# A change to a kernel

A Trainium2 kernel in raw Bass. Each change is traced through the code before it is run; then its result is given, and at the end why.

## The inputs

The reference program's inputs, by name, type and shape:

~~~text
x: float32 [4, 1024, 1024]
ctx_1024: float32 [4, 1024, 512]
L0_attn_w_qkv: float32 [1024, 3072]
L0_attn_w_out: float32 [1024, 1024]
L0_xattn_Wq: float32 [128, 512]
L0_xattn_bq: float32 [128]
L0_xattn_Wk: float32 [128, 512]
L0_xattn_bk: float32 [128]
L0_ffn_select_weight: float32 [8, 1024, 8]
L0_ffn_select_mean_diff: float32 [8, 1024]
L0_ffn_imp_center: float32 [8]
L0_ffn_imp_slope: float32 [8]
L0_ffn_lora_update: float32 [8, 1024, 8]
L0_ffn_lora_degen: float32 [8, 1024, 8]
L0_ffn_bias_w: float32 [8, 1024]
L0_ffn_debias_w: float32 [8, 1024]
~~~

## The kernel

This version passes the check below. Parts that the changes do not touch are left out, as marked.

~~~python
from contextlib import ExitStack
import concourse.bass as bass
from concourse import mybir
F32 = mybir.dt.float32
F32R = mybir.dt.float32r
BF16 = mybir.dt.bfloat16
ALU = mybir.AluOpType
ACT = mybir.ActivationFunctionType
AX_X = mybir.AxisListType.X
P = 128
BATCH, SEQ, DM = 4, 1024, 1024
HEADS, HD = 16, 64
PAIRS = HEADS // 2
TB = SEQ // P
KC = DM // P
CTX, CD = 512, 128
CC = CTX // P
EXPERTS, SEL, LOW = 8, 8, 8
FW = EXPERTS * SEL + EXPERTS * LOW + EXPERTS
GK = EXPERTS * LOW + EXPERTS
HALF = 512
EPS = 1e-5
NEG = -1e10
PARTS = 4
A, B = 0, 1
def attention_order(last):
    parts = [("proj", t, h, k) for t in range(3) for h in range(2) for k in range(PARTS)]
    order = []
    def scores(j, *blocks):
        order.extend(("scores", j, qb) for qb in blocks)
    def project():
        if not last:
            order.append(parts.pop(0))
            if order[-1] == ("proj", 1, 1, PARTS - 1):
                order.append(("stack", "next"))
    for qb in range(4):
        scores(A, qb)
        project()
        if qb == 1:
            order.append(("stack", B))
    order.append(("vturn", A))
    steps = [(j, g, kb) for j in (A, B) for g in range(2) for kb in range(4 * g + 4)]
    between = {0: (A, 4, 5), 1: (A, 6), 2: (A, 7), 4: (B, 0), 5: (B, 1), 6: (B, 2), 7: (B, 3),
               12: (B, 4, 5), 13: (B, 6), 14: (B, 7)}
    for n, step in enumerate(steps):
        order.append(("turn", *step))
        if n in between:
            scores(*between[n])
        if n == 9:
            order.append(("vturn", B))
        if n not in (0, 5, 9, 12):
            project()
        if n >= 1:
            order.append(("mix", *steps[n - 1]))
    order.append(("mix", *steps[-1]))
    assert last or not parts
    return order
def decoder_layer(nc, x, w_qkv, w_out, ctx_t, w_ctx, b_ctx, w_ffn, v_ffn, w_up, center, slope, out):
    es = ExitStack()
    with es:
        def sem(name):
            return es.enter_context(nc.semaphore(name))
        def sb(stack, name, shape, dt=F32):
            return stack.enter_context(nc.sbuf_tensor(name, shape, dt))
        ident = sb(es, "ident", [P, P])
        ident_bf = sb(es, "ident_bf", [P, P], BF16)
        mask_bf = sb(es, "mask_bf", [P, P], BF16)
        ffn_hi = sb(es, "ffn_hi", [P, KC, FW], F32R)
        ffn_lo = sb(es, "ffn_lo", [P, KC, FW], F32R)
        up_hi = sb(es, "up_hi", [GK, DM], F32R)
        up_lo = sb(es, "up_lo", [GK, DM], F32R)
        ffn_c = sb(es, "ffn_c", [P, FW])
        center_b = sb(es, "center_b", [P, EXPERTS])
        slope_b = sb(es, "slope_b", [P, EXPERTS])
        rank = sb(es, "rank", [P, EXPERTS])
        neg_half = sb(es, "neg_half", [P, 1])
        bias_c = sb(es, "bias_c", [P, 2])
        otx = sb(es, "otx", [P, TB, KC, P])
        w_raw = sb(es, "w_raw", [P, 2, CC, P])
        w_hi = sb(es, "w_hi", [P, 3, CC, P], F32R)
        w_lo = sb(es, "w_lo", [P, 3, CC, P], F32R)
        bn = sb(es, "bn", [P, 2, 2, 6])
        mv = sb(es, "mv", [P, 2, 2])
        veps = sb(es, "veps", [P, 2])
        rstd = sb(es, "rstd", [P, 2])
        low = sb(es, "low", [P, 2 * HEADS])
        den = sb(es, "den", [P, 2 * HEADS])
        rden = sb(es, "rden", [P, 2 * HEADS])
        with ExitStack() as s0:
            ffn_raw = sb(s0, "ffn_raw", [P, KC, FW])
            vec_raw = sb(s0, "vec_raw", [P, KC, 2 * EXPERTS])
            ffn_prod = sb(s0, "ffn_prod", [P, KC, FW])
            up_raw = sb(s0, "up_raw", [GK, DM])
            ones = sb(s0, "ones", [P, P])
        with ExitStack() as s1:
            xt_hi = sb(s1, "xt_hi", [P, KC, SEQ], F32R)
            xt_lo = sb(s1, "xt_lo", [P, KC, SEQ], F32R)
            with ExitStack() as s2:
                x_in = sb(s2, "x_in", [P, 2, DM])
                xn = sb(s2, "xn", [P, 2, DM])
            qkv = sb(s1, "qkv", [P, 3, SEQ])
            q_st = [sb(s1, f"q_st{j}", [P, SEQ], F32R) for j in range(2)]
            k_hi = [sb(s1, f"k_hi{j}", [P, SEQ], F32R) for j in range(2)]
            k_lo = [sb(s1, f"k_lo{j}", [P, SEQ], F32R) for j in range(2)]
            v_st = [sb(s1, f"v_st{j}", [P, TB, 2 * HD], F32R) for j in range(2)]
            probs = sb(s1, "probs", [P, TB * (TB + 1) // 2 * P])
            pt_hi = sb(s1, "pt_hi", [P, 2, HALF], F32R)
            pt_lo = sb(s1, "pt_lo", [P, 2, HALF], F32R)
            o_lo = sb(s1, "o_lo", [HD, HALF])
        with ExitStack() as s3:
            wo_hi = sb(s3, "wo_hi", [P, KC, DM], F32R)
            wo_lo = sb(s3, "wo_lo", [P, KC, DM], F32R)
            wo_raw = sb(s3, "wo_raw", [P, 2, DM])
            o_hi = sb(s3, "o_hi", [P, 2, KC, P], F32R)
            o_rest = sb(s3, "o_rest", [P, 2, KC, P], F32R)
            x_res = sb(s3, "x_res", [P, 2, DM])
        with ExitStack() as s4:
            at_hi = sb(s4, "at_hi", [P, KC, DM], F32R)
            at_lo = sb(s4, "at_lo", [P, KC, DM], F32R)
            with ExitStack() as s5:
                wc_raw = sb(s5, "wc_raw", [P, 2, CC, CD])
                wc_hi = sb(s5, "wc_hi", [P, 2, CC, CD], F32R)
                wc_lo = sb(s5, "wc_lo", [P, 2, CC, CD], F32R)
                ctx_raw = sb(s5, "ctx_raw", [P, CC, HALF])
                ctx_hi = sb(s5, "ctx_hi", [P, CC, HALF], F32R)
                ctx_lo = sb(s5, "ctx_lo", [P, CC, HALF], F32R)
                qk_hi = sb(s5, "qk_hi", [P, 2, SEQ], F32R)
                qk_lo = sb(s5, "qk_lo", [P, 2, SEQ], F32R)
                c_probs = sb(s5, "c_probs", [P, 2, SEQ])
            with ExitStack() as s6:
                xn2 = sb(s6, "xn2", [P, DM])
                xn3 = sb(s6, "xn3", [P, DM])
                t2_hi = sb(s6, "t2_hi", [P, KC, P], F32R)
                t2_lo = sb(s6, "t2_lo", [P, KC, P], F32R)
                t3_hi = sb(s6, "t3_hi", [P, KC, P], F32R)
                t3_lo = sb(s6, "t3_lo", [P, KC, P], F32R)
                sel_u = sb(s6, "sel_u", [P, EXPERTS * SEL])
                sel_sq = sb(s6, "sel_sq", [P, EXPERTS * SEL])
                g8 = sb(s6, "g8", [P, 12, EXPERTS])
                g1 = sb(s6, "g1", [P, 8])
                low_h = sb(s6, "low_h", [P, GK])
                lt_hi = sb(s6, "lt_hi", [GK, P], F32R)
                lt_lo = sb(s6, "lt_lo", [GK, P], F32R)
        ps_s = [es.enter_context(nc.psum_tensor(f"ps_s{i}", [P, DM], F32)) for i in range(2)]
        ps_t = [es.enter_context(nc.psum_tensor(f"ps_t{i}", [P, HALF], F32)) for i in range(2)]
        ps_o = es.enter_context(nc.psum_tensor("ps_o", [P, HALF], F32))
        ps_p = es.enter_context(nc.psum_tensor("ps_p", [P, HALF], F32))
        phase_done = sem("phase_done")
        passed = sem("passed")
        PHASES = 5
        setup_in, setup_cst, setup_prod, setup_mm, setup_split = (
            sem(n) for n in ("setup_in", "setup_cst", "setup_prod", "setup_mm", "setup_split"))
        ln_in = [sem(f"ln_in{s}") for s in range(2)]
        ln_bn, ln_mv, ln_ve, ln_rs, ln_xn, ln_turn, ln_hi, ln_lo = (
            sem(n) for n in ("ln_bn", "ln_mv", "ln_ve", "ln_rs", "ln_xn", "ln_turn", "ln_hi", "ln_lo"))
        w_in = [sem(f"w_in{s}") for s in range(2)]
        w_hi_ok, w_split, part_ok, proj_out = (sem(n) for n in ("w_hi_ok", "w_split", "part_ok", "proj_out"))
        q_hi_ok, k_hi_ok, k_lo_ok, stack_ok = (sem(n) for n in ("q_hi_ok", "k_hi_ok", "k_lo_ok", "stack_ok"))
        scores_ok, low_ok, exp_ok, rden_ok, norm_ok = (
            sem(n) for n in ("scores_ok", "low_ok", "exp_ok", "rden_ok", "norm_ok"))
        turn_ok, hi_ok, lo_ok, mix_ok, o_lo_ok, o_ok = (
            sem(n) for n in ("turn_ok", "hi_ok", "lo_ok", "mix_ok", "o_lo_ok", "o_ok"))
        wo_in = [sem(f"wo_in{s}") for s in range(2)]
        wo_hi_ok, wo_ok, st_hi, st_ok, out_mm, x1_ok = (
            sem(n) for n in ("wo_hi_ok", "wo_ok", "st_hi", "st_ok", "out_mm", "x1_ok"))
        xr_in = [sem(f"xr_in{s}") for s in range(2)]
        c_win, c_in, c_whi, c_wok, c_hi, c_split, c_mm, c_qhi, c_qk = (
            sem(n) for n in ("c_win", "c_in", "c_whi", "c_wok", "c_hi", "c_split", "c_mm", "c_qhi", "c_qk"))
        e_mm, e_mx, e_neg, e_exp, e_rd, e_norm, e_turn, e_hi, e_lo = (
            sem(n) for n in ("e_mm", "e_mx", "e_neg", "e_exp", "e_rd", "e_norm", "e_turn", "e_hi", "e_lo"))
        t_bn, t_mv, t_ve, t_rs, t_xn2, t_xn3 = (sem(n) for n in ("t_bn", "t_mv", "t_ve", "t_rs", "t_xn2", "t_xn3"))
        t_turn, t_hi, t_lo, xm_ok, x2_ok = (sem(n) for n in ("t_turn", "t_hi", "t_lo", "xm_ok", "x2_ok"))
        f_mm, f_step, f_e, f_z, f_w, f_x, f_g, l_turn, l_hi, l_ok, u_mm, y_ok, y_out = (
            sem(n) for n in ("f_mm", "f_step", "f_e", "f_z", "f_w", "f_x", "f_g", "l_turn", "l_hi", "l_ok", "u_mm", "y_ok", "y_out"))
        C_EXP, C_LO, C_TURN, C_MIX, C_O, C_PROJ, C_SCORES, C_PART, C_SPLIT = 2, 2, 26, 24, 1, 1, 16, 8, 2
        C_LN_TURN, C_LN, C_OUT, C_ONE = 4, 2, 2, 1
        body, tail_body = attention_order(False), attention_order(True)
        TURNS = sum(e[0] in ("turn", "vturn") for e in body)
        MIXES = sum(e[0] == "mix" for e in body)
        TURNS_B = PAIRS * TURNS
        PROJ = 6 * PARTS
        assert TURNS % 2 == 0 and C_TURN == TURNS and C_MIX == MIXES
        def numbered(order, kinds):
            n, at = 0, {}
            for e in order:
                if e[0] in kinds:
                    at[e] = n
                    n += 1
            return at
        body_turns, body_mixes = numbered(body, ("turn", "vturn")), numbered(body, ("mix",))
        assert numbered(tail_body, ("turn", "vturn")) == body_turns
        assert numbered(tail_body, ("mix",)) == body_mixes
        prev_last_turn = {g: body_turns[("turn", B, g, 4 * g + 3)] for g in range(2)}
        def off(qb):
            return qb * (qb + 1) // 2 * P
        def cols(g, kb):
            return max(kb - 4 * g, 0) * P
        def opposite(j):
            return slice(HD * (1 - j), HD * (1 - j) + HD)
        def own(j):
            return slice(HD * j, HD * j + HD)
        def f(ap):
            return ap.bitcast(F32)
        def alone(eng):
            eng.sem_inc(passed, 1)
        def end_phase(eng, b, k):
            alone(eng)
            eng.drain().then_inc(phase_done, 1)
            eng.wait_ge(phase_done, b * (5 * PHASES) + 5 * (k + 2))
            alone(eng)
        def end_setup(eng):
            eng.drain().then_inc(phase_done, 1)
            eng.wait_ge(phase_done, 5)
        def turns4(ps, half):
            return ps[:, :].rearrange("p (k t) -> p k t", k=4)
        def turn_base(b, i, k):
            base = b * (4 * TB)
            if isinstance(i, int):
                if k == 0:
                    return base + (0 if i == 0 else 2 if i == 1 else 4 * i - 2)
                return base + (4 * i + 4 if i < TB - 1 else 4 * TB - 2)
            return base + i * 4 - 2 if k == 0 else base + i * 4 + 4
        def norm_base(b, i, k):
            base = b * (2 * TB)
            if k == 0:
                return base + (0 if isinstance(i, int) and i == 0 else i * 2 - 1)
            return base + (2 * TB - 1 if isinstance(i, int) and i == TB - 1 else i * 2 + 2)
        with nc.Block() as block:
# ... lines 229 to 282 left out
            def _(pe):
                def split_mm(ps, lhs, rhs, n, steps, start, stop):
                    for k in steps:
                        (lh, ll), (rh, rl) = lhs(k), rhs(k)
                        pe.matmul(ps, lh, rh, start=start and k == steps[0], stop=False)
                        pe.matmul(ps, lh, rl, start=False, stop=False)
                        mm = pe.matmul(ps, ll, rh, start=False, stop=stop and k == steps[-1])
                    return mm
# ... lines 291 to 296 left out
                def project(b, pair, t, h, k):
                    n = b * PAIRS + pair
                    piece = k * 2 // PARTS
                    if k == 0:
                        pe.wait_ge(proj_out, n * 6 + 2 * t + h + C_PROJ)
                    if h == 0 and k * 2 % PARTS == 0:
                        pe.wait_ge(w_split, n * 6 + 2 * t + piece + 1 + C_SPLIT)
                    slot = (2 * t + piece) % 3
                    split_mm(ps_p[:, :],
                             lambda c: (w_hi[:, slot, c - CC * piece, :], w_lo[:, slot, c - CC * piece, :]),
                             lambda c: (xt_hi[:, c, h * HALF:(h + 1) * HALF], xt_lo[:, c, h * HALF:(h + 1) * HALF]),
                             HALF, list(range(KC // PARTS * k, KC // PARTS * (k + 1))), k == 0,
                             k == PARTS - 1).then_inc(part_ok, 1)
                def turn_values(b, pair, j, turn, bank):
                    pe.wait_ge(lo_ok, turn + C_LO - 1)
                    pe.wait_ge(proj_out, (b * PAIRS + pair) * 6 + 6 + C_PROJ)
                    alone(pe)
                    for kb in range(TB):
                        mm = pe.transpose(bank[:, kb * HD:(kb + 1) * HD],
                                          qkv[own(j), 2, kb * P:(kb + 1) * P], ident[own(j), own(j)])
                    mm.then_inc(turn_ok, 1)
                def attend(b, hp, order):
                    n = b * PAIRS + hp
                    t0 = b * TURNS_B + hp * TURNS
                    for e in order:
                        if e[0] == "scores":
                            _, j, qb = e
                            i, w = 8 * j + qb, (qb + 1) * P
                            pe.wait_ge(exp_ok, n * 16 + i + C_EXP - 1)
                            if qb == 0:
                                pe.wait_ge(stack_ok, n * 2 + j + 1)
                            q = q_st[j][:, qb * P:(qb + 1) * P]
                            for c in range(0, w, HALF):
                                d = min(c + HALF, w)
                                o = ps_s[qb % 2][:, c:d]
                                pe.matmul(o, q, k_hi[j][:, c:d], start=True, stop=False)
                                pe.matmul(o, q, k_lo[j][:, c:d], start=False, stop=True)
                            mm = pe.matmul(ps_s[qb % 2][:, w - P:w], ident_bf[:, :], mask_bf[:, :],
                                           start=False, stop=True, skip_group_check=True)
                            mm.then_inc(scores_ok, 1)
                        elif e[0] == "turn":
                            _, j, g, kb = e
                            pe.wait_ge(lo_ok, t0 + body_turns[e] + C_LO - 1)
                            if kb == 0:
                                pe.wait_ge(norm_ok, n * 16 + 8 * j + 4 * g + 4)
                            for qb in range(max(4 * g, kb), 4 * g + 4):
                                mm = pe.transpose(ps_t[body_turns[e] % 2][:, (qb - 4 * g) * P:(qb - 4 * g + 1) * P],
                                                  probs[:, off(qb) + kb * P:off(qb) + (kb + 1) * P], ident[:, :])
                            mm.then_inc(turn_ok, 1)
                        elif e[0] == "mix":
# ... lines 347 to 368 left out
                with pe.Fori(0, BATCH) as b:
# ... lines 370 to 409 left out
                    def energy(mb):
                        if mb >= 2:
                            pe.wait_ge(e_exp, b * TB + mb - 1)
                        q = slice(mb * P, (mb + 1) * P)
                        for h in range(2):
                            r = slice(h * HALF, (h + 1) * HALF)
                            mm = split_mm(ps_s[mb % 2][:, r], lambda c: (qk_hi[:, 0, q], qk_lo[:, 0, q]),
                                          lambda c: (qk_hi[:, 1, r], qk_lo[:, 1, r]), HALF, [0], True, True)
                        mm.then_inc(e_mm, 1)
                    def turn_energy(mb):
                        pe.wait_ge(e_norm, b * TB + mb + 1)
                        for h in range(2):
                            if mb >= 1:
                                pe.wait_ge(e_lo, b * (2 * TB) + 2 * mb + h - 1)
                            for c in range(4):
                                mm = pe.transpose(ps_t[h][:, c * P:(c + 1) * P],
                                                  c_probs[:, mb % 2, (4 * h + c) * P:(4 * h + c + 1) * P], ident[:, :])
                            mm.then_inc(e_turn, 1)
# ... lines 428 to 433 left out
                    def turn_block(i, k, src, ready):
                        pe.wait_ge(ready, b * TB + i + 1)
                        for h in range(2):
                            pe.wait_ge(t_lo, turn_base(b, i, k) + h + 1)
                            for c in range(4):
                                mm = pe.transpose(ps_t[h][:, c * P:(c + 1) * P],
                                                  src[:, (4 * h + c) * P:(4 * h + c + 1) * P], ident[:, :])
                            mm.then_inc(t_turn, 1)
                    def cross(i, h):
                        if h == 0:
                            pe.wait_ge(t_lo, turn_base(b, i, 0) + 2 + 2)
                            pe.wait_ge(x2_ok, b * TB + i + 1)
                        r = slice(h * HALF, (h + 1) * HALF)
                        mm = split_mm(ps_s[0][:, r], lambda c: (t2_hi[:, c, :], t2_lo[:, c, :]),
                                      lambda c: (at_hi[:, c, r], at_lo[:, c, r]), HALF, list(range(KC)), True, True)
                        mm.then_inc(xm_ok, 1)
                    def select(i):
                        pe.wait_ge(t_lo, turn_base(b, i, 1) + 2 + 2)
                        pe.wait_ge(f_g, b * TB + i + 1)
                        split_mm(ps_p[:, 0:FW], lambda c: (t3_hi[:, c, :], t3_lo[:, c, :]),
                                 lambda c: (ffn_hi[:, c, :], ffn_lo[:, c, :]), FW, list(range(KC)),
                                 True, True).then_inc(f_mm, 1)
                    def turn_low(i):
                        pe.wait_ge(f_g, b * TB + i + 1 + 1)
                        pe.wait_ge(l_ok, b * TB + i + 1)
                        pe.transpose(ps_o[0:GK, 0:P], low_h[:, :], ident[:, :]).then_inc(l_turn, 1)
                    def expand(i):
                        pe.wait_ge(l_ok, b * TB + i + 1 + 1)
                        pe.wait_ge(y_ok, b * TB + i + 1)
                        for h in range(2):
                            r = slice(h * HALF, (h + 1) * HALF)
                            mm = split_mm(ps_s[1][:, r], lambda c: (lt_hi[:, :], lt_lo[:, :]),
                                          lambda c: (up_hi[:, r], up_lo[:, r]), HALF, [0], True, True)
                        mm.then_inc(u_mm, 1)
                    def tail_block(i, first, second, lastone):
                        cross(i, 0)
                        if not first and not second:
                            turn_low(i - 2)
                        if not first:
                            turn_block(i - 1, 1, xn3, t_xn3)
                        if not first and not second:
                            expand(i - 2)
                        cross(i, 1)
                        if not lastone:
                            turn_block(i + 1, 0, xn2, t_xn2)
                        if not first:
                            select(i - 1)
                    turn_block(0, 0, xn2, t_xn2)
# ... lines 482 to 494 left out
            def _(act):
# ... lines 496 to 498 left out
                def project(b, pair, t, h, k, reuse):
                    if k < PARTS - 1:
                        return
                    n = b * PAIRS + pair
                    act.wait_ge(part_ok, n * PROJ + (2 * t + h + 1) * PARTS + C_PART)
                    if reuse is not None:
                        if t < 2:
                            act.wait_ge(stack_ok, n * 2)
                        else:
                            act.wait_ge(turn_ok, reuse + 1 + C_TURN)
                    act.activation(qkv[:, t, h * HALF:(h + 1) * HALF], ps_p[:, :], ACT.Copy,
                                   scale=-(HD ** -0.5) if t == 0 else 1.0).then_inc(proj_out, 1)
                def stack(b, pair, j):
                    n = b * PAIRS + pair
                    act.wait_ge(proj_out, n * 6 + 4 + C_PROJ)
                    act.wait_ge(scores_ok, n * 16 + 8 * j + 8 - 16 + C_SCORES)
                    act.activation(q_st[j][own(j), :], qkv[own(j), 0, :], ACT.Copy).then_inc(q_hi_ok, 1)
                    act.activation(k_hi[j][own(j), :], qkv[own(j), 1, :], ACT.Copy)
                    act.activation(k_hi[j][opposite(j), :], qkv[own(j), 1, :], ACT.Copy).then_inc(k_hi_ok, 1)
                def split_values(j, turn, bank, mixes):
                    act.wait_ge(turn_ok, turn + 1 + C_TURN)
                    act.wait_ge(mix_ok, mixes + C_MIX)
                    act.activation(v_st[j][:, :, 0:HD], bank[:, :].rearrange("p (k d) -> p k d", d=HD),
                                   ACT.Copy).then_inc(hi_ok, 1)
                def attend(b, hp, order):
                    n = b * PAIRS + hp
                    t0 = b * TURNS_B + hp * TURNS
                    for e in order:
                        if e[0] == "scores":
                            _, j, qb = e
                            i, w = 8 * j + qb, (qb + 1) * P
                            act.wait_ge(low_ok, n * 16 + i + 1)
                            if qb % 4 == 0:
                                if j == B:
                                    act.wait_ge(turn_ok, t0 + body_turns[("turn", A, qb // 4, 4 * (qb // 4) + 3)] + 1 + C_TURN)
                                else:
                                    act.wait_ge(turn_ok, t0 - TURNS + prev_last_turn[qb // 4] + 1 + C_TURN)
                            act.activation(probs[:, off(qb):off(qb) + w], ps_s[qb % 2][:, 0:w], ACT.Exp,
                                           bias=low[:, i:i + 1], scale=-1.0,
                                           accum_out=den[:, i:i + 1]).then_inc(exp_ok, 1)
# ... lines 539 to 550 left out
                                act.activation(o_lo[:, :], ps_o[HD:P, :], ACT.Copy).then_inc(o_lo_ok, 1)
                        elif e[0] == "vturn":
                            bank = ps_t[body_turns[e] % 2]
                            split_values(e[1], t0 + body_turns[e], bank, n * MIXES - (MIXES // 2 if e[1] == A else 0))
                        elif e[0] == "stack":
                            if e[1] == B:
                                stack(b, hp, B)
                            else:
                                stack(b, hp + 1, A)
                        elif e[0] == "proj":
                            project(b, hp + 1, *e[1:], reuse=t0 + body_turns[("vturn", B)])
                with act.Fori(0, BATCH) as b:
                    with act.Fori(0, TB // 2) as v:
                        for s in range(2):
                            for h in range(2):
                                act.wait_ge(ln_turn, b * (2 * TB) + v * 4 + 2 * s + h + 1 + C_LN_TURN)
                                act.activation(xt_hi[:, 4 * h:4 * h + 4, bass.ts(v * 2 + s, P)], turns4(ps_t[h], h),
                                               ACT.Copy).then_inc(ln_hi, 1)
                    end_phase(act, b, 0)
                    for t in range(3):
                        for h in range(2):
                            project(b, 0, t, h, PARTS - 1, None)
                    stack(b, 0, A)
                    with act.Fori(0, PAIRS - 1) as hp:
                        attend(b, hp, body)
                    attend(b, PAIRS - 1, tail_body)
                    end_phase(act, b, 1)
                    with act.Fori(0, KC // 2) as v:
                        for s in range(2):
                            act.wait_ge(wo_in[s], b * (16 * KC // 2) + v * 16 + 16)
                            act.activation(wo_hi[:, v * 2 + s, :], wo_raw[:, s, :], ACT.Copy).then_inc(wo_hi_ok, 1)
                    with act.Fori(0, TB // 2) as v:
                        for s in range(2):
                            act.wait_ge(out_mm, b * TB + v * 2 + s + 1)
                            act.activation(o_hi[:, s, :, :], otx[:, v * 2 + s, :, :], ACT.Copy).then_inc(st_hi, 1)
                    end_phase(act, b, 2)
                    act.wait_ge(c_win, b * 16 + 16)
                    act.activation(wc_hi[:, :, :, :], wc_raw[:, :, :, :], ACT.Copy).then_inc(c_whi, 1)
                    for h in range(2):
                        act.wait_ge(c_in, b * 32 + h * 16 + 16)
                        if h == 1:
                            act.wait_ge(c_mm, b * 4 + 2)
                        act.activation(ctx_hi[:, :, :], ctx_raw[:, :, :], ACT.Copy).then_inc(c_hi, 1)
                        for t in range(2):
                            act.wait_ge(c_mm, b * 4 + 2 * h + t + 1)
                            act.activation(qk_hi[:, t, h * HALF:(h + 1) * HALF], ps_t[t][:, :], ACT.Identity,
                                           bias=bias_c[:, t:t + 1], scale=1.0).then_inc(c_qhi, 1)
                    def turned(mb):
                        for h in range(2):
                            act.wait_ge(e_turn, b * (2 * TB) + 2 * mb + h + 1)
                            act.activation(at_hi[:, 4 * h:4 * h + 4, mb * P:(mb + 1) * P], turns4(ps_t[h], h),
                                           ACT.Copy).then_inc(e_hi, 1)
                    for mb in range(TB):
                        act.wait_ge(e_neg, b * TB + mb + 1)
                        if mb >= 2:
                            act.wait_ge(e_turn, b * (2 * TB) + 2 * mb - 2)
                        act.activation(c_probs[:, mb % 2, :], ps_s[mb % 2][:, :], ACT.Exp, bias=low[:, 8 + mb:9 + mb],
                                       scale=1.0, accum_out=den[:, mb:mb + 1]).then_inc(e_exp, 1)
                        if mb >= 1:
                            turned(mb - 1)
                    turned(TB - 1)
                    end_phase(act, b, 3)
                    def turned_block(i, k, dst, used):
                        used()
                        for h in range(2):
                            act.wait_ge(t_turn, turn_base(b, i, k) + h + 1)
                            act.activation(dst[:, 4 * h:4 * h + 4, :], turns4(ps_t[h], h), ACT.Copy).then_inc(t_hi, 1)
                    def second(i):
                        turned_block(i, 0, t2_hi, lambda: act.wait_ge(xm_ok, b * (2 * TB) + i * 2) if not isinstance(i, int) or i > 0 else None)
                    def third(i):
                        turned_block(i, 1, t3_hi, lambda: act.wait_ge(f_mm, b * TB + i) if not isinstance(i, int) or i > 0 else None)
                    def gate(i):
                        act.wait_ge(f_z, b * TB + i + 1)
                        act.activation(g8[:, 5, :], g8[:, 4, :], ACT.Exp, scale=-1.0).then_inc(f_e, 1)
                    def lowered(i):
                        act.wait_ge(l_turn, b * TB + i + 1)
                        act.wait_ge(u_mm, b * TB + i + 1)
                        act.activation(lt_hi[:, :], ps_o[0:GK, 0:P], ACT.Copy).then_inc(l_hi, 1)
                    def tail_block(i, first, second_, lastone):
                        if not first and not second_:
                            lowered(i - 2)
                        if not first:
                            third(i - 1)
                        if not lastone:
                            second(i + 1)
                        if not first:
                            gate(i - 1)
                    second(0)
                    tail_block(0, True, False, False)
                    tail_block(1, False, True, False)
                    with act.Fori(2, TB - 1) as i:
                        tail_block(i, False, False, False)
                    tail_block(TB - 1, False, False, True)
                    lowered(TB - 2)
                    third(TB - 1)
                    gate(TB - 1)
                    lowered(TB - 1)
                    end_phase(act, b, 4)
            @block.vector
            def _(dve):
                dve.wait_ge(setup_in, 96)
                for lo_c, hi_c, src in ((0, 64, 0), (64, 128, EXPERTS)):
                    dve.tensor_tensor(
                        ffn_prod[:, :, lo_c:hi_c].rearrange("p k (n s) -> p k n s", s=SEL),
                        ffn_raw[:, :, lo_c:hi_c].rearrange("p k (n s) -> p k n s", s=SEL),
                        vec_raw[:, :, src:src + EXPERTS].unsqueeze(3).broadcast_to([P, KC, EXPERTS, SEL]), ALU.mult)
                dve.tensor_tensor(ffn_prod[:, :, 128:FW], ffn_raw[:, :, 128:FW], vec_raw[:, :, 0:EXPERTS],
                                  ALU.mult).then_inc(setup_prod, 1)
                dve.tensor_copy(ffn_hi[:, :, :], ffn_raw[:, :, :]).then_inc(setup_split, 1)
                dve.tensor_copy(up_hi[:, :], up_raw[:, :]).then_inc(setup_split, 1)
                dve.wait_ge(setup_split, 2)
                dve.tensor_tensor(ffn_lo[:, :, :], ffn_raw[:, :, :], f(ffn_hi[:, :, :]), ALU.subtract)
                dve.tensor_tensor(up_lo[:, :], up_raw[:, :], f(up_hi[:, :]), ALU.subtract)
                dve.wait_ge(setup_mm, 1)
                dve.tensor_copy(ffn_c[:, :], ps_p[:, 0:FW])
                end_setup(dve)
                dve.sem_inc(lo_ok, C_LO)
                dve.sem_inc(o_ok, C_O)
                for s, c in ((ln_xn, 2), (ln_lo, 2), (wo_ok, 2), (x1_ok, 2), (c_split, 1), (t_lo, 2), (x2_ok, 1),
                             (f_g, 1), (l_ok, 1), (y_ok, 1)):
                    dve.sem_inc(s, c)
                def stack(b, pair, j):
                    n = b * PAIRS + pair
                    dve.wait_ge(q_hi_ok, n * 2 + j + 1)
                    dve.tensor_tensor(q_st[j][opposite(j), :], qkv[own(j), 0, :], f(q_st[j][own(j), :]), ALU.subtract)
                    dve.wait_ge(k_hi_ok, n * 2 + j + 1)
                    dve.tensor_tensor(k_lo[j][own(j), :], qkv[own(j), 1, :], f(k_hi[j][own(j), :]),
                                      ALU.subtract).then_inc(k_lo_ok, 1)
                    dve.wait_ge(k_lo_ok, n * 2 + j + 1)
                    dve.tensor_copy(k_lo[j][opposite(j), :], f(k_lo[j][own(j), :])).then_inc(stack_ok, 1)
                def split_values(j, turn, bank):
                    dve.wait_ge(hi_ok, turn + 1)
                    dve.tensor_tensor(v_st[j][:, :, HD:2 * HD], bank[:, :].rearrange("p (k d) -> p k d", d=HD),
                                      f(v_st[j][:, :, 0:HD]), ALU.subtract).then_inc(lo_ok, 1)
                def attend(b, hp, order):
                    n = b * PAIRS + hp
                    t0 = b * TURNS_B + hp * TURNS
                    pending = []
                    def invert():
                        while pending:
                            i = pending.pop(0)
                            dve.wait_ge(exp_ok, n * 16 + i + 1 + C_EXP)
                            dve.reciprocal(rden[:, i:i + 1], den[:, i:i + 1]).then_inc(rden_ok, 1)
                    for e in order:
                        if e[0] == "scores":
                            _, j, qb = e
                            i, w = 8 * j + qb, (qb + 1) * P
                            dve.wait_ge(scores_ok, n * 16 + i + 1 + C_SCORES)
                            dve.tensor_reduce(low[:, i:i + 1], ps_s[qb % 2][:, 0:w], AX_X, ALU.min).then_inc(low_ok, 1)
                            invert()
                            pending.append(i)
                        elif e[0] == "turn":
                            _, j, g, kb = e
                            c, m = cols(g, kb), body_mixes[("mix", j, g, kb)]
                            dve.wait_ge(hi_ok, t0 + body_turns[e] + 1)
                            dve.tensor_tensor(pt_lo[:, m % 2, c:HALF], ps_t[body_turns[e] % 2][:, c:HALF],
                                              f(pt_hi[:, m % 2, c:HALF]), ALU.subtract).then_inc(lo_ok, 1)
                            invert()
                        elif e[0] == "mix":
                            _, j, g, kb = e
                            if kb == 4 * g + 3:
                                dve.wait_ge(o_lo_ok, n * 4 + 2 * j + g + 1)
                                dve.tensor_tensor(otx[own(j), 4 * g:4 * g + 4, hp, :],
                                                  ps_o[0:HD, :].rearrange("p (t q) -> p t q", q=P),
                                                  o_lo[:, :].rearrange("p (t q) -> p t q", q=P),
                                                  ALU.add).then_inc(o_ok, 1)
                        elif e[0] == "vturn":
                            split_values(e[1], t0 + body_turns[e], ps_t[body_turns[e] % 2])
                            invert()
                        elif e[0] == "stack":
                            if e[1] == B:
                                stack(b, hp, B)
                            else:
                                stack(b, hp + 1, A)
                    invert()
                def split_heads(b, v, s):
                    tb = v * 2 + s
                    dve.wait_ge(st_hi, b * TB + tb + 1)
                    dve.tensor_tensor(o_rest[:, s, :, :], otx[:, tb, :, :], f(o_hi[:, s, :, :]),
                                      ALU.subtract).then_inc(st_ok, 1)
                def add_out(b, v, s):
                    tb = v * 2 + s
                    dve.wait_ge(out_mm, b * TB + tb + 1 + C_OUT)
                    dve.wait_ge(xr_in[s], b * (16 * TB // 2) + v * 16 + 16)
                    dve.tensor_tensor(otx[:, tb, :, :].rearrange("p k t -> p (k t)"), ps_s[s][:, :], x_res[:, s, :],
                                      ALU.add).then_inc(x1_ok, 1)
                def stats(src, s, n_bn, ok_bn, ok_mv):
                    alone(dve)
                    for h in range(2):
                        ins = dve.bn_stats(bn[:, s, h, :], src[:, h * HALF:(h + 1) * HALF])
                    ins.then_inc(ok_bn, 1)
                    dve.wait_ge(ok_bn, n_bn)
                    alone(dve)
                    dve.bn_aggr(mv[:, s, :], bn[:, s, :, :].rearrange("p h c -> p (h c)")).then_inc(ok_mv, 1)
                with dve.Fori(0, BATCH) as b:
                    with dve.Fori(0, TB // 2) as v:
                        for s in range(2):
                            dve.wait_ge(ln_in[s], b * (16 * TB // 2) + v * 16 + 16)
                            stats(x_in[:, s, :], s, b * TB + v * 2 + s + 1, ln_bn, ln_mv)
                        for s in range(2):
                            dve.wait_ge(ln_rs, b * TB + v * 2 + s + 1)
                            dve.wait_ge(ln_turn, b * (2 * TB) + v * 4 + 2 * s - 2 + C_LN_TURN)
                            dve.tensor_scalar(xn[:, s, :], x_in[:, s, :], mv[:, s, 0:1], rstd[:, s:s + 1],
                                              ALU.subtract, ALU.mult).then_inc(ln_xn, 1)
                        for s in range(2):
                            for h in range(2):
                                dve.wait_ge(ln_hi, b * (2 * TB) + v * 4 + 2 * s + h + 1)
                                r = bass.ts(v * 2 + s, P)
                                dve.tensor_tensor(xt_lo[:, 4 * h:4 * h + 4, r], turns4(ps_t[h], h),
                                                  f(xt_hi[:, 4 * h:4 * h + 4, r]), ALU.subtract).then_inc(ln_lo, 1)
                    end_phase(dve, b, 0)
                    stack(b, 0, A)
                    with dve.Fori(0, PAIRS - 1) as hp:
                        attend(b, hp, body)
                    attend(b, PAIRS - 1, tail_body)
                    end_phase(dve, b, 1)
                    with dve.Fori(0, KC // 2) as v:
                        for s in range(2):
                            dve.wait_ge(wo_hi_ok, b * KC + v * 2 + s + 1)
                            dve.tensor_tensor(wo_lo[:, v * 2 + s, :], wo_raw[:, s, :], f(wo_hi[:, v * 2 + s, :]),
                                              ALU.subtract).then_inc(wo_ok, 1)
                    for s in range(2):
                        split_heads(b, 0, s)
                    with dve.Fori(0, TB // 2 - 1) as v:
                        for s in range(2):
                            add_out(b, v, s)
                            split_heads(b, v + 1, s)
                    for s in range(2):
                        add_out(b, TB // 2 - 1, s)
                    end_phase(dve, b, 2)
                    dve.wait_ge(c_whi, b + 1)
                    dve.tensor_tensor(wc_lo[:, :, :, :], wc_raw[:, :, :, :], f(wc_hi[:, :, :, :]),
                                      ALU.subtract).then_inc(c_wok, 1)
                    for h in range(2):
                        dve.wait_ge(c_hi, b * 2 + h + 1)
                        dve.tensor_tensor(ctx_lo[:, :, :], ctx_raw[:, :, :], f(ctx_hi[:, :, :]),
                                          ALU.subtract).then_inc(c_split, 1)
                        for t in range(2):
                            dve.wait_ge(c_qhi, b * 4 + 2 * h + t + 1)
                            dve.scalar_tensor_tensor(out=qk_lo[:, t, h * HALF:(h + 1) * HALF], in0=ps_t[t][:, :],
                                                     scalar=bias_c[:, t:t + 1],
                                                     in1=f(qk_hi[:, t, h * HALF:(h + 1) * HALF]),
                                                     op0=ALU.add, op1=ALU.subtract).then_inc(c_qk, 1)
                    def turned(mb):
                        for h in range(2):
                            dve.wait_ge(e_hi, b * (2 * TB) + 2 * mb + h + 1)
                            r = slice(mb * P, (mb + 1) * P)
                            dve.tensor_tensor(at_lo[:, 4 * h:4 * h + 4, r], turns4(ps_t[h], h),
                                              f(at_hi[:, 4 * h:4 * h + 4, r]), ALU.subtract).then_inc(e_lo, 1)
                    for mb in range(TB):
                        dve.wait_ge(e_mm, b * TB + mb + 1)
                        dve.tensor_reduce(low[:, mb:mb + 1], ps_s[mb % 2][:, :], AX_X, ALU.max).then_inc(e_mx, 1)
                        dve.wait_ge(e_mx, b * TB + mb + 1)
                        dve.tensor_scalar(low[:, 8 + mb:9 + mb], low[:, mb:mb + 1], -1.0, None, ALU.mult).then_inc(e_neg, 1)
                        if mb >= 1:
                            turned(mb - 1)
                        dve.wait_ge(e_exp, b * TB + mb + 1)
                        dve.reciprocal(rden[:, mb:mb + 1], den[:, mb:mb + 1]).then_inc(e_rd, 1)
                    turned(TB - 1)
                    end_phase(dve, b, 3)
                    def flat(i):
                        return otx[:, i, :, :].rearrange("p k t -> p (k t)")
                    def norm(i, k, dst, ok):
                        n = norm_base(b, i, k)
                        stats(flat(i), k, n + 1, t_bn, t_mv)
                        dve.wait_ge(t_rs, n + 1)
                        if k == 0:
                            if not isinstance(i, int) or i > 0:
                                dve.wait_ge(t_turn, turn_base(b, i - 1, 0) + 2)
                        elif not isinstance(i, int) or i > 0:
                            dve.wait_ge(t_turn, turn_base(b, i - 1, 1) + 2)
                        dve.tensor_scalar(dst[:, :], flat(i), mv[:, k, 0:1], rstd[:, k:k + 1], ALU.subtract,
                                          ALU.mult).then_inc(ok, 1)
                    def turned_block(i, k, lo_t, hi_t):
                        for h in range(2):
                            dve.wait_ge(t_hi, turn_base(b, i, k) + h + 1)
                            dve.tensor_tensor(lo_t[:, 4 * h:4 * h + 4, :], turns4(ps_t[h], h),
                                              f(hi_t[:, 4 * h:4 * h + 4, :]), ALU.subtract).then_inc(t_lo, 1)
                    def cross(i):
                        dve.wait_ge(xm_ok, b * (2 * TB) + i * 2 + 2)
                        dve.tensor_tensor(flat(i), ps_s[0][:, :], flat(i), ALU.add).then_inc(x2_ok, 1)
                    STEPS = 13
                    def gate(i):
                        base = (b * TB + i) * STEPS
                        count = [0]
                        def step(ins):
                            count[0] += 1
                            ins.then_inc(f_step, 1)
                            dve.wait_ge(f_step, base + count[0])
                        dve.wait_ge(f_mm, b * TB + i + 1)
                        step(dve.tensor_tensor(sel_u[:, :], ps_p[:, 0:64], ffn_c[:, 0:64], ALU.subtract))
                        dve.tensor_tensor(sel_sq[:, :], sel_u[:, :], sel_u[:, :], ALU.mult)
                        step(dve.tensor_scalar(g1[:, 0:1], mv[:, 1, 1:2], float(DM), rstd[:, 1:2], ALU.mult, ALU.mult))
                        step(dve.tensor_scalar(g1[:, 1:2], g1[:, 0:1], rstd[:, 1:2], None, ALU.mult))
                        dve.tensor_reduce(g8[:, 0, :], sel_sq[:, :].rearrange("p (n s) -> p n s", s=SEL), AX_X, ALU.add)
                        step(dve.scalar_tensor_tensor(out=g8[:, 1, :], in0=ps_p[:, 128:FW], scalar=-2.0,
                                                      in1=ffn_c[:, 128:FW], op0=ALU.mult, op1=ALU.add))
                        step(dve.tensor_scalar(g8[:, 2, :], g8[:, 1, :], g1[:, 1:2], None, ALU.add))
                        step(dve.reciprocal(g8[:, 1, :], g8[:, 2, :]))
                        step(dve.tensor_tensor(g8[:, 3, :], g8[:, 0, :], g8[:, 1, :], ALU.mult))
                        step(dve.tensor_tensor(g8[:, 2, :], g8[:, 3, :], center_b[:, :], ALU.subtract))
                        dve.tensor_tensor(g8[:, 4, :], g8[:, 2, :], slope_b[:, :], ALU.mult).then_inc(f_z, 1)
                        dve.tensor_tensor(low_h[:, 0:64], ps_p[:, 64:128], ffn_c[:, 64:128], ALU.subtract)
                        dve.wait_ge(f_e, b * TB + i + 1)
                        step(dve.tensor_scalar(g8[:, 6, :], g8[:, 5, :], 1.0, None, ALU.add))
                        step(dve.reciprocal(g8[:, 7, :], g8[:, 6, :]))
                        step(dve.tensor_reduce(g1[:, 2:3], g8[:, 7, :], AX_X, ALU.max))
                        dve.tensor_scalar(g1[:, 4:5], g1[:, 2:3], -1.0, 1.0, ALU.mult, ALU.add)
                        step(dve.scalar_tensor_tensor(out=g8[:, 8, :], in0=g8[:, 7, :], scalar=g1[:, 2:3],
                                                      in1=rank[:, :], op0=ALU.is_equal, op1=ALU.mult))
                        step(dve.tensor_reduce(g1[:, 3:4], g8[:, 8, :], AX_X, ALU.max))
                        assert count[0] == STEPS
                        dve.tensor_scalar(low_h[:, 64:GK], g8[:, 8, :], g1[:, 3:4], g1[:, 2:3], ALU.is_equal,
                                          ALU.mult).then_inc(f_w, 1)
                        dve.wait_ge(f_w, b * TB + i + 1)
                        lh = low_h[:, 0:64].rearrange("p (n h) -> p n h", h=LOW)
                        dve.tensor_tensor(lh, lh, low_h[:, 64:GK].unsqueeze(2).broadcast_to([P, EXPERTS, LOW]),
                                          ALU.mult).then_inc(f_g, 1)
                        dve.scalar_tensor_tensor(out=flat(i), in0=xn3[:, :], scalar=g1[:, 4:5], in1=flat(i),
                                                 op0=ALU.mult, op1=ALU.add).then_inc(f_x, 1)
                    def lowered(i):
                        dve.wait_ge(l_hi, b * TB + i + 1)
                        dve.tensor_tensor(lt_lo[:, :], ps_o[0:GK, 0:P], f(lt_hi[:, :]), ALU.subtract).then_inc(l_ok, 1)
                    def finish(i):
                        dve.wait_ge(u_mm, b * TB + i + 1 + 1)
                        dve.wait_ge(f_x, b * TB + i + 1)
                        dve.tensor_tensor(flat(i), ps_s[1][:, :], flat(i), ALU.add).then_inc(y_ok, 1)
                    def tail_block(i, first, second_, lastone):
                        if not lastone:
                            norm(i + 1, 0, xn2, t_xn2)
                        if not first and not second_:
                            lowered(i - 2)
                        if not first:
                            turned_block(i - 1, 1, t3_lo, t3_hi)
                        if not first and not second_:
                            finish(i - 2)
                        cross(i)
                        if not lastone:
                            turned_block(i + 1, 0, t2_lo, t2_hi)
                        if not first:
                            gate(i - 1)
                        dve.wait_ge(x2_ok, b * TB + i + 2)
# ... lines 893 to 908 left out
            def _(pool):
# ... lines 910 to 922 left out
                def split_piece(n, k):
                    slot = k % 3
                    pool.wait_ge(w_in[k % 2], n * 48 + 16 * (k // 2 + 1))
                    if not (isinstance(n, int) and n == 0 and k < 2):
                        t, half = divmod(k - 3, 2)
                        pool.wait_ge(part_ok, n * PROJ + (2 * t + 1) * PARTS + (half + 1) * (PARTS // 2) + C_PART)
# ... lines 929 to 935 left out
                def project(b, pair, t, h, k):
                    if (h, k) == (0, 0):
                        split_piece(b * PAIRS + pair, 2 * t + 2)
                    if (h, k) == (1, PARTS // 2):
                        split_piece(b * PAIRS + pair, 2 * t + 3)
                def attend(b, hp, order):
                    n = b * PAIRS + hp
                    for e in order:
                        if e[0] == "scores":
                            _, j, qb = e
                            i, r = 8 * j + qb, slice(off(qb), off(qb + 1))
                            pool.wait_ge(rden_ok, n * 16 + i + 1)
                            alone(pool)
                            pool.tensor_scalar(probs[:, r], probs[:, r], rden[:, i:i + 1], 1.0, ALU.mult,
                                               ALU.mult).then_inc(norm_ok, 1)
                        elif e[0] == "proj":
                            project(b, hp + 1, *e[1:])
                def inverse_sigma(s, n, mv_ok, ve_ok, rs_ok):
                    pool.wait_ge(mv_ok, n + 1)
                    alone(pool)
                    pool.tensor_scalar(veps[:, s:s + 1], mv[:, s, 1:2], EPS, 1.0, ALU.add, ALU.mult).then_inc(ve_ok, 1)
                    pool.wait_ge(ve_ok, n + 1)
                    pool.tensor_tensor(rstd[:, s:s + 1], veps[:, s:s + 1], neg_half[:, :], ALU.pow).then_inc(rs_ok, 1)
# ... lines 959 to 982 left out
                    def tail_norm(i, k):
                        inverse_sigma(k, norm_base(b, i, k), t_mv, t_ve, t_rs)
# ... lines 985 to 992 left out
def kernel(x, ctx_1024, L0_attn_w_qkv, L0_attn_w_out, L0_xattn_Wq, L0_xattn_bq, L0_xattn_Wk, L0_xattn_bk,
# ... lines 994 to 998 left out
    def by_columns(w, n):
        return np.asarray(w).transpose(1, 0, 2).reshape(DM, n)
# ... lines 1001 to 1018 left out
    args = [nc.dram_tensor(f"in_{n}", a.shape, mybir.dt.from_np(a.dtype), kind="ExternalInput").ap()
            for n, a in arrays.items()]
    out = nc.dram_tensor("out", (BATCH, TB, P, DM), F32, kind="ExternalOutput").ap()
# ... lines 1022 to 1025 left out
~~~

## The check

Each version is built for the chip and then run in the instruction-level simulator with its race detector on. The run must end, and the outputs must be finite and agree with the reference within bounds. A version can fail by a data race, a semaphore race, a deadlock, NaN or inf, wrong values, a read of memory that it has not written, or a refusal by the build. The simulator fills memory that was never written with NaN and refuses most reads of bytes that still belong to an earlier tile. The race detector takes semaphore waits and drains, with what follows from them, as order. Queue order serves between TensorE's matmuls and transposes, except in the row-tile case below; on another engine it does not order a compute instruction's write after an earlier compute instruction's read, whatever the distance. It also counts as data races, when nothing orders them, two engines on one PSUM bank and 32-partition quadrant, reads included; two matmuls from different row tiles of one tiling mode into one bank and quadrant; and two Pool instructions in which different Q7 cores both read or both write the same 16 partitions, the cores being counted from each operand's start partition. A wait on an engine's compute instruction covers its earlier compute instructions. Most reads of SBUF or PSUM bytes last written under another tensor's name are refused, padding included.

## Change 1, to the kernel above

~~~diff
--- before.py
+++ after.py
@@ -33,22 +33,23 @@
             order.append(parts.pop(0))
             if order[-1] == ("proj", 1, 1, PARTS - 1):
                 order.append(("stack", "next"))
-    for qb in range(4):
+    for qb in range(6):
         scores(A, qb)
         project()
         if qb == 1:
             order.append(("stack", B))
     order.append(("vturn", A))
     steps = [(j, g, kb) for j in (A, B) for g in range(2) for kb in range(4 * g + 4)]
-    between = {0: (A, 4, 5), 1: (A, 6), 2: (A, 7), 4: (B, 0), 5: (B, 1), 6: (B, 2), 7: (B, 3),
-               12: (B, 4, 5), 13: (B, 6), 14: (B, 7)}
+    between = {0: (A, 6), 1: (A, 7), 4: (B, 0), 5: (B, 1), 6: (B, 2), 7: (B, 3),
+               12: (B, 4), 13: (B, 5), 14: (B, 6), 15: (B, 7)}
+    projected = {1: 1, 2: 1, 3: 1, 4: 1, 5: 2, 6: 1, 7: 1, 9: 1, 11: 1, 13: 1, 14: 1, 15: 2, 17: 2, 19: 1, 21: 1}
     for n, step in enumerate(steps):
         order.append(("turn", *step))
         if n in between:
             scores(*between[n])
         if n == 9:
             order.append(("vturn", B))
-        if n not in (0, 5, 9, 12):
+        for _ in range(projected.get(n, 0)):
             project()
         if n >= 1:
             order.append(("mix", *steps[n - 1]))
~~~

### Trace

1. The diff, in order.
 - The opening loop runs `range(6)`: scores A0..A5, each followed by one `project()`. It touches `ps_s`, `ps_p`, `probs`, `low`, `den`.
 - `between` changes: A6 at n=0, A7 at n=1, B0..B3 at n=4..7 as before, B4..B7 at n=12, 13, 14, 15.
 - `projected` gives the number of projection parts per step.

2. Do the parts still total 24? Opening: 6. The dictionary: 1+1+1+1+2+1+1+1+1+1+1+2+2+1+1 = 18. The total is 24, so `assert last or not parts` holds. Turns remain 24+2=26 and mixes 24. Index 0 is vturn A, n=0..9 are 1..10, vturn B is 11, n=10..23 are 12..25. The numbering and the ps_t banks by parity do not move, and the tail body has the same numbers.

3. Can exp of A4, now ahead of vturn A, overwrite `probs` too soon? For qb=4 ACT waits `t0 - TURNS + prev_last_turn[1] + 1 + C_TURN`. With t0=0 that is -26+25+1+26 = 26, the initial credit. For hp=1 it is 52, the previous pair's last turn, already issued by PE. B0 waits for turn (A,0,3) at n=3 and is scored after n=4; B4 waits for turn (A,1,7) at n=11 and is scored after n=12. Those waits close both the overwrite and a possible cycle.

4. Do the projections still meet their buffers? Part 4, (0,0,3), falls at qb=3. ACT's copy waits `stack_ok, n * 2`, with n the next pair, so both current stacks are needed; stack B was queued after qb=1. Part 16 falls at n=11 and emits stack "next", which needs the current pair's eight A scores, complete after n=1. Part 20, the first t=2 copy, falls at n=15 and waits for vturn B from n=9. Weight piece 2t+2 is split at (t,0,0) and 2t+3 at (t,1,2): piece 3 at part 7 (n=1), used at part 11 (n=5); piece 5 at part 15 (n=9), used at part 19 (n=15). `split_piece` is partly left out; its printed waits show no cycle here.

5. `ps_s` still alternates by qb, A7 in bank pair 1 followed by B0 in 0, and PE waits `exp_ok, n * 16 + i + C_EXP - 1`, which frees the tensor last used two scores ago.

6. Which normalisation does each first turn need, and has its reciprocal been issued? PE waits `norm_ok, n * 16 + 8 * j + 4 * g + 4` when kb=0. Pool raises `norm_ok` after `rden_ok, n * 16 + i + 1`. DVE issues the reciprocal in `invert()`. In a scores event, `invert()` comes before `pending.append(i)`, so score i is inverted only by a later scores, turn or vturn event.
 - n=0 (A, g=0) needs 4: A3 is inverted at A4's event. Closed.
 - n=4 (A, g=1) needs 8: A7 is pending after n=1 and inverted in the turn event n=2. Closed.
 - n=12 (B, g=0) needs 12: B3, from n=7, is inverted at n=8. Closed.
 - n=16 (B, g=1) needs 16: B7 is now scored at n=15. This one needs following.

7. Events after ("scores", B, 7) at n=15: two proj, mix of step 14, then turn 16. DVE has no branch for proj. Its mix branch contains no `invert()`, and step 14 is (B,0,2), not a closing mix. No stack or vturn falls here. So DVE reaches turn 16 with pending=[15].
 In that branch `dve.wait_ge(hi_ok, t0 + body_turns[e] + 1)` precedes `invert()`. Turn 16 has index 18, so with t0=0 DVE waits for hi_ok 19.

8. Who can supply 19? One `hi_ok` increment belongs to each turn or vturn. ACT's turn branch is left out, but the copied values come from the ps_t contents that PE's turn 16 makes, and PE issues it only after norm_ok reaches 0+8+4+4=16. Pool's sixteenth norm waits for rden_ok 16. The sixteenth reciprocal is the pending one behind DVE's own wait. The ring is DVE hi_ok 19, PE turn 16, Pool norm 16, DVE reciprocal 16. In the old order B7 came at n=14, so turn 15's `invert()` issued it before n=16.

9. The ring depends on program order alone and arises in the first pair, b=0, hp=0, on every schedule, unless the unprinted ACT branch raised hi_ok without the turn, which its role as first half of the split makes implausible. Steps 2 to 5 show no earlier race or stale read in the moved work. The forecast is a deadlock at turn (B,1,0).

Verdict before the run: it deadlocks (chance of passing: 3 in 100).

### Result

The version deadlocked.

~~~text
DeadlockException: Deadlock detected!
simulate(): machine quiescent with 15 timeline(s) still parked — deadlock:
  Core 0: DVE waits for ACT, ACT waits for PE, PE waits for PL, PL waits for DVE.
  The program has branches, so an instruction said to be still to come may never run.
  Core 0: DVE is stuck at I-3995 (TensorTensor, kernel.py:707): hi_ok (Sem133) is 18 and must be >= 19. ACT I-2667 (Activation, kernel.py:522) adds 1 on each pass of its loop, and ACT is stuck in that loop at I-2874; 51 more instructions would add to it.
  Core 0: ACT is stuck at I-2874 (RegisterAlu, just before kernel.py:545): turn_ok (Sem132) is 44 and must be >= 45. PE I-708 (Matmult, kernel.py:316) adds 1 on each pass of its loop, and PE is stuck in that loop at I-1053; 51 more instructions would add to it.
  Core 0: PE is stuck at I-1053 (Matmult, ker
~~~

## Trying a fix

Steps 7 and 8 found it: DVE holds at `hi_ok` 18 of 19, ACT at `turn_ok` 44 of 45; the PE line is cut. `15: (B, 7)` set it off. The repair must issue B7's reciprocal before turn 16; `invert()` in DVE's mix branch does, keeping the new schedule.

~~~diff
--- before.py
+++ after.py
@@ -710,4 +710,5 @@
                         elif e[0] == "mix":
                             _, j, g, kb = e
+                            invert()
                             if kb == 4 * g + 3:
                                 dve.wait_ge(o_lo_ok, n * 4 + 2 * j + g + 1)
~~~

Mix 14 follows B7 and precedes turn 16 in both bodies, so DVE now inverts B7 there. Its only wait is for B7's exp, which ACT runs before its own mix 14 and which needs nothing later from DVE. Reciprocal order and counts stay the same. Each earlier mix gains the same wait, always on an exp already queued. The remaining risk is a fault in the moved projections or left-out lines that the deadlock hid. Chance of passing: 88 in 100.

The patched version passed the check.

The run confirms that an `invert()` before turn (B,1,0) breaks the ring; the patched version was not run on a chip. The whole change is kept. The forecast's "Each earlier mix gains the same wait" is false: only mixes after a scores event in the same step find `pending` filled. Mixes (A,0,3) and (A,1,7) now add behind the reciprocals of B0 and B4. Calling `invert()` before the turn's `hi_ok` wait is another place; it was not run.

## Why change 1 failed

The deciding rule is that an engine cannot pass a wait to reach the instruction that would satisfy it. Before the change, the `invert()` of turn (B,0,3) at n=15 issued B7's reciprocal in time, because B7 was scored at n=14. The Trainium skill's PSUM page calls the VectorE queue strict FIFO, so a chip would hang too (not run).

The trace in hindsight. The cause was reached. Steps 6 to 8 decided it, and the counts in steps 2 and 4 hold. Step 8 rested on left-out lines for ACT's turn branch; the message settles that doubt, since ACT is itself stuck waiting for PE's turn. The message names PE waiting for Pool and Pool for DVE, but is cut before their semaphores; `norm_ok` and `rden_ok` are read from the printed waits. Step 6's "only by a later scores, turn or vturn event" leaves out the `invert()` after the loop, which comes too late to matter here. Step 4's doubt about the left-out part of `split_piece` is not settled by the failing run, which stops before the last parts, but the patched version shows no deadlock there in the simulator.

To carry over. When a reordering of events moves a producer whose follow-up work is deferred in a list such as `pending`, find the event that flushes the list and check that it comes before any wait on the same engine that depends on that work.
